# A change to a kernel

A Trainium2 kernel in raw Bass for eight cores. Each change is traced through the code before it is run; then its result is given, and at the end why.

## The inputs

From the reference program:

~~~python
kernel_name = 'mk_seq_postln_d1_jaxref_1024_168f1f'
def setup_inputs(seed: int = 0):
    np.random.seed(seed)
    _w = jnp.asarray
    def _L0_attn_setup():
        import jax, jax.numpy as jnp
        import numpy as np
        EMBED_DIM = 1024
        NUM_HEADS = 16
        HEAD_DIM = EMBED_DIM // NUM_HEADS
        def _kernel_exp(x):
            return jnp.exp(x - jnp.max(x, axis=-1, keepdims=True))
        key = jax.random.key(seed)
        ks = jax.random.split(key, 9)
        s = 1.0 / np.sqrt(EMBED_DIM)
        inp = {'x': jax.random.normal(ks[0], (4, 8192, EMBED_DIM), dtype=jnp.float32)}
        for i, name in enumerate(['q', 'k', 'v', 'o']):
            inp[f'W{name}'] = jax.random.uniform(ks[1 + 2 * i], (EMBED_DIM, EMBED_DIM), jnp.float32, -s, s)
            inp[f'b{name}'] = jax.random.uniform(ks[2 + 2 * i], (EMBED_DIM,), jnp.float32, -s, s)
        return inp
    _L0_attn_in = _L0_attn_setup()
    def _L0_ffn_setup():
        import jax, jax.numpy as jnp
        import numpy as np
        EPS = 1e-05
        def _quantize(W):
            gamma = jnp.mean(jnp.abs(W))
            return jnp.clip(jnp.round(W / (gamma + EPS)), -1.0, 1.0)
        key = jax.random.key(seed)
        k_x, k_w1, k_b1, k_w2, k_b2 = jax.random.split(key, 5)
        n_embd = 1024
        d_ff = 4 * n_embd
        B, S = (4, 4096)
        bound1 = 1.0 / np.sqrt(n_embd)
        bound2 = 1.0 / np.sqrt(d_ff)
        x = jax.random.normal(k_x, (B, S, n_embd), dtype=jnp.float32)
        W1 = jax.random.uniform(k_w1, (d_ff, n_embd), jnp.float32, -bound1, bound1)
        b1 = jax.random.uniform(k_b1, (d_ff,), jnp.float32, -bound1, bound1)
        W2 = jax.random.uniform(k_w2, (n_embd, d_ff), jnp.float32, -bound2, bound2)
        b2 = jax.random.uniform(k_b2, (n_embd,), jnp.float32, -bound2, bound2)
        return {'x': x, 'W1': W1, 'b1': b1, 'W2': W2, 'b2': b2}
    _L0_ffn_in = _L0_ffn_setup()
    _d = {
        "L0_attn_x": _L0_attn_in["x"],
        "L0_attn_Wq": _L0_attn_in["Wq"],
        "L0_attn_bq": _L0_attn_in["bq"],
        "L0_attn_Wk": _L0_attn_in["Wk"],
        "L0_attn_bk": _L0_attn_in["bk"],
        "L0_attn_Wv": _L0_attn_in["Wv"],
        "L0_attn_bv": _L0_attn_in["bv"],
        "L0_attn_Wo": _L0_attn_in["Wo"],
        "L0_attn_bo": _L0_attn_in["bo"],
        "L0_ffn_W1": _L0_ffn_in["W1"],
        "L0_ffn_b1": _L0_ffn_in["b1"],
        "L0_ffn_W2": _L0_ffn_in["W2"],
        "L0_ffn_b2": _L0_ffn_in["b2"],
    }
    _x0 = _d["L0_attn_x"]
    _d["L0_attn_x"] = jax.random.normal(jax.random.fold_in(jax.random.key(seed), 1), (16, 2048, 1024), dtype=_x0.dtype)
    del _x0
    return _d
~~~

## The kernel

This version passes the check below. Parts that the changes do not touch are left out, as marked.

~~~python
import numpy as np
import concourse.bass as bass
import concourse.mybir as mybir
from concourse.bass_utils import run_bass_kernel_spmd
from concourse.alu_op_type import AluOpType
F32 = mybir.dt.float32
BF16 = mybir.dt.bfloat16
F16 = mybir.dt.float16
F8 = mybir.dt.float8e4
AF = mybir.ActivationFunctionType
AX = mybir.AxisListType
OP = AluOpType
NCORES = 8
NSEQ = 2
S = 2048
D = 1024
# ... lines 17 to 26 left out
NS = 8
# ... lines 28 to 38 left out
AT_W = 1376
AT_WV = AT_W + 57344
AT_X = AT_WV + 57344
AT_KV = AT_X + 31744
# ... lines 43 to 82 left out
def gams(m, slot):
# ... lines 84 to 88 left out
    if m >= NS:
# ... lines 90 to 103 left out
def build_program():
# ... lines 105 to 129 left out
    def stack(at, end, specs):
        got, open_ = {}, []
        if at:
            g = nc.sbuf_tensor(f"pad{at}_{specs[0][0]}", [128, at // 4], F32)
            g.__enter__()
            open_.append(g)
        size = at
        for name, shape, dt in specs:
            g = nc.sbuf_tensor(name, shape, dt)
            got[name] = g.__enter__()
            open_.append(g)
            size += -(-int(np.prod(shape[1:])) * {F32: 4, BF16: 2, F16: 2, F8: 1}[dt] // 32) * 32
        assert size <= end, (specs[0][0], size, end)
        for g in reversed(open_):
            g.__exit__(None, None, None)
        return got
    def two(m, name):
        return [m[name + "0"], m[name + "1"]]
    m = stack(AT_COM, AT_W, [("ident", [128, 128], F32), ("b1_c", [128, F4C], F32), ("db1", [128, NJ], F32),
                              ("thr", [128, 4], F32), ("gsum2", [2, 1], F32), ("epsc", [128, 1], F32),
                              ("ksrow", [8, 128], F32), ("bmx", [1, 1], F32), ("hs", [128, 2], F32)])
    ident, b1_c, db1, thr, gsum2, epsc, ksrow, bmx, hs = (
        m[n] for n in ("ident", "b1_c", "db1", "thr", "gsum2", "epsc", "ksrow", "bmx", "hs"))
    m = stack(AT_X, AT_KV, [("xa0", [128, NP, 128], F32), ("xb0", [128, NP, 128], F32),
                            ("xa1", [128, NP, 128], F32), ("xb1", [128, NP, 128], F32)] +
              [(f"xS{i}", [128, 4, 128], F32) for i in (1, 2, 3, 4)] + [("xlo", [128, 7, 4, 128], BF16)])
    xa, xb, xlo = two(m, "xa"), two(m, "xb"), m["xlo"]
    xS1, xS2, xS3, xS4 = (m[f"xS{i}"] for i in (1, 2, 3, 4))
    m = stack(AT_KV, AT_RA, [("kv0", [128, 8 * 129], F32), ("kv1", [128, 8 * 129], F32)])
    kvacc = two(m, "kv")
    def x_hi(w, i):
        if i in (0, 4):
            return cut(xa[w % 2], "p c (t two) -> p c t two")[:, i:i + 4, :, 1]
        if i == 5:
            return cut(xb[w % 2], "p c (t two) -> p c t two")[:, 4:8, :, 1]
        return cut({1: xS2, 2: xS3, 3: xS1, 6: xS4}[i], "p c (t two) -> p c t two")[:, :, :, 1]
    wkT_ = stack(AT_W, AT_WV, [("wkT_", [128, 7, 2, 4, 512], BF16)])["wkT_"]
    wvT_ = stack(AT_WV, AT_X, [("wvT_", [128, 7, 2, 4, 512], BF16)])["wvT_"]
    wbuf = {}
    for at, n in ((AT_WV + 8192, "q22"), (AT_WV + 24576, "q11"), (AT_WV + 40960, "q21")):
        m = stack(at, AT_X, [(f"wk{n}{p}", [128, 2, 512], F32) for p in (0, 1)])
        for p in (0, 1):
            wbuf["k", p, n] = m[f"wk{n}{p}"]
    m = stack(AT_RA, SB_END, [("kk0", [128, D], F32), ("kk1", [128, D], F32),
                              ("vp0", [128, 8 * 129], F32), ("vp1", [128, 8 * 129], F32),
                              ("bk_r", [128, D], F32), ("u2k", [128, 512], F32), ("u3k", [128, 512], F32),
                              ("u2v", [128, 512], F32), ("u3v", [128, 512], F32),
                              ("nmk0", [128, H], F32), ("nmk1", [128, H], F32), ("absps", [128, 80], F32),
                              ("wsl0", [128, D], F32), ("wsl1", [128, D], F32), ("scr0", [128, D], F8),
                              ("qout0", [128, 8, 512], F8), ("wring", [128, 4, 2, 512], BF16),
                              ("wt1", [128, 512], F32), ("wt2", [128, 512], F32)])
    kk, vp, nmk, wsl = two(m, "kk"), two(m, "vp"), two(m, "nmk"), two(m, "wsl")
    bk_r, u2k, u3k, u2v, u3v, absps = (m[n] for n in ("bk_r", "u2k", "u3k", "u2v", "u3v", "absps"))
    scr0, wring, wt1, wt2 = (m[n] for n in ("scr0", "wring", "wt1", "wt2"))
    qout = [m["qout0"]]
    at_wsl = AT_RA + 8192 + 8256 + 4096 + 8192 + 128 + 320
    m = stack(AT_RA + 8192 + 8256 + 4096, at_wsl, [("wkq120", [128, 2, 512], F32), ("wkq121", [128, 2, 512], F32)])
    wbuf["k", 0, "q12"], wbuf["k", 1, "q12"] = m["wkq120"], m["wkq121"]
    m = stack(at_wsl, SB_END, [(f"wv{n}0", [128, 2, 512], F32) for n in W_RAW] +
              [("wvq111", [128, 2, 512], F32), ("wvq121", [128, 2, 512], F32), ("xk", [128, 4, 128], BF16)])
    for n in W_RAW:
        wbuf["v", 0, n] = m[f"wv{n}0"]
    wbuf["v", 1, "q11"], wbuf["v", 1, "q12"], xk = m["wvq111"], m["wvq121"], m["xk"]
    wbuf["v", 1, "q21"] = stack(AT_KV, AT_RA, [("wvq211", [128, 2, 512], F32)])["wvq211"]
    wbuf["v", 1, "q22"] = stack(AT_KV + 4128, AT_RA, [("wvq221", [128, 2, 512], F32)])["wvq221"]
    wagain = {"q12": wbuf["v", 0, "q11"], "q22": wbuf["v", 0, "q22"], "q21": wbuf["v", 0, "q21"]}
    for w in "kv":
        for p in (0, 1):
            for t, n in (("t1", "q11"), ("t3", "q12"), ("t2", "q22"), ("n4", "q21")):
                wbuf[w, p, t] = wagain[n] if w == "v" and p and n != "q11" else wbuf[w, p, n]
    gsl = [stack(AT_KV + 4128, AT_RA, [("gsl0", [128, D], F32)])["gsl0"],
           stack(at_wsl + 8192 + 1024, SB_END, [("gsl1", [128, D], F32)])["gsl1"],
           stack(at_wsl + 20480, SB_END, [("gsl2", [128, D], F32)])["gsl2"]]
    m = stack(at_wsl + 8192 + 1024 + 4096, SB_END, [("bv_r", [128, D], F32), ("qout1", [128, 8, 512], F8)])
    bv_r = m["bv_r"]
    qout.append(m["qout1"])
    wqT_ = stack(AT_W, AT_WV, [("wqT_", [128, 7, 2, 4, 512], BF16)])["wqT_"]
    m = stack(AT_WV, AT_X, [("wo0", [128, 2, D], BF16), ("wo1", [128, 2, D], BF16),
                            ("qb0", [128, D], F32), ("qb1", [128, D], F32),
                            ("qs0", [128, D], F32), ("qs1", [128, D], F32),
                            ("mh", [128, NP, D], BF16), ("ml", [128, NP, D], BF16)])
    wo, qb, qs, mh, ml = two(m, "wo"), two(m, "qb"), two(m, "qs"), m["mh"], m["ml"]
    m = stack(AT_RA, SB_END, [("bq_r", [128, D], F32), ("ksrep", [128, D], F32),
                              ("u2q", [128, 512], F32), ("u3q", [128, 512], F32),
                              ("qTh0", [128, NP, 128], BF16), ("qTh1", [128, NP, 128], BF16),
                              ("qTl0", [128, NP, 128], BF16), ("qTl1", [128, NP, 128], BF16),
                              ("bo_r", [128, D], F32), ("xt0", [128, D], F32), ("xt1", [128, D], F32),
                              ("x10", [128, D], F32), ("x11", [128, D], F32),
                              ("x1T0", [128, NP, 128], F32), ("x1T1", [128, NP, 128], F32),
                              ("kvTh", [128, NP, 128], BF16), ("kvTl", [128, NP, 128], BF16),
                              ("junk", [128, D], BF16), ("nma0", [128, H], F32), ("nma1", [128, H], F32),
                              ("den0", [128, H], F32), ("den1", [128, H], F32), ("lnt", [128, 16], F32)])
    bq_r, ksrep, bo_r, u2q, u3q = (m[n] for n in ("bq_r", "ksrep", "bo_r", "u2q", "u3q"))
    qTh, qTl, xt, x1, x1T, nm, den = (two(m, n) for n in ("qTh", "qTl", "xt", "x1", "x1T", "nma", "den"))
    kvTh, kvTl, junk, lnt = (m[n] for n in ("kvTh", "kvTl", "junk", "lnt"))
    m = stack(AT_RA + 32768, SB_END, [(f"wox{i}", [128, 2, D], BF16) for i in range(4)])
    wox = [m[f"wox{i}"] for i in range(4)]
    m = stack(AT_KV, AT_RA, [("wok0", [128, 2, D], BF16), ("wok1", [128, 2, D], BF16)])
    wok = two(m, "wok")
    def wo_at(si, pr):
        if si == 0:
            return wox[pr - 2] if 2 <= pr < 6 else wo[pr % 2]
        return (wo[0], wo[1], wok[0], wok[1])[pr % 4]
    m = stack(AT_W, AT_B1, [("xq0", [128, 4, 256], F32), ("xq1", [128, 4, 256], F32),
                             ("xq2", [128, 4, 256], F32), ("xq3", [128, 4, 256], F32),
                             ("tT1", [128, 4, 256], F32), ("tT2", [128, 4, 256], F32),
                             ("tT3", [128, 4, 256], F32), ("tN4", [128, 4, 256], F32),
                             ("boph0", [128, 7, 4, 256], BF16), ("bopl0", [128, 7, 4, 256], F16),
                             ("s1p0", [128, 256], F32), ("s1p1", [128, 256], F32),
                             ("u2p0", [128, 256], F32), ("u2p1", [128, 256], F32)])
    xq = [m[f"xq{i}"] for i in range(4)]
    tT1, tT2, tT3, tN4 = m["tT1"], m["tT2"], m["tT3"], m["tN4"]
    boph, bopl, s1p, u2p = [m["boph0"]], [m["bopl0"]], two(m, "s1p"), two(m, "u2p")
    m = stack(AT_B1, AT_RB, [("w1s", [128, NJ, 7, 4, 128], F8),
                               ("u3p0", [128, 256], F32), ("u3p1", [128, 256], F32)])
    w1s, u3p = m["w1s"], two(m, "u3p")
    m = stack(AT_RB, SB_END, [(f"st{q}{b}", [128, 2, 4, 128], F32) for q in (11, 12, 21, 22) for b in (0, 1)] +
              [("boph1", [128, 7, 4, 256], BF16), ("bopl1", [128, 7, 4, 256], F16),
               ("vsl0", [128, D], F32), ("vsl1", [128, D], F32),
               ("vout0", [128, 8, 512], F8), ("vout1", [128, 8, 512], F8), ("vscr", [128, D], F8)])
    st11, st12, st21, st22 = (two(m, f"st{q}") for q in (11, 12, 21, 22))
    boph.append(m["boph1"])
    bopl.append(m["bopl1"])
    vsl, vout, vscr = two(m, "vsl"), two(m, "vout"), m["vscr"]
    at_bop1 = AT_RB + 32768
    at_vsl = at_bop1 + 28672
    m = stack(AT_W, AT_W + 61440, [("fA11", [128, NJ, 128], F32), ("fA21", [128, NJ, 128], F32),
                                     ("fA220", [128, NJ, 128], F32), ("fS1", [128, NJ, 128], F32),
                                     ("fS2", [128, NJ, 128], F32), ("fS3", [128, NJ, 128], F32),
                                     ("lA11", [128, NJ, 128], F16), ("lS2", [128, NJ, 128], F16),
                                     ("lS1", [128, NJ, 128], F16)])
    fA11, fA21, fA22, fS1, fS2, fS3 = m["fA11"], m["fA21"], [m["fA220"]], m["fS1"], m["fS2"], m["fS3"]
    lA11, lS2, lS1 = m["lA11"], m["lS2"], m["lS1"]
    m = stack(AT_B1, AT_B1 + 57344, [("w2b", [128, 5, NJ, 512], F8), ("fA12", [128, NJ, 128], F32),
                                     ("fS4", [128, NJ, 128], F32)])
    w2b, fA12, fS4 = m["w2b"], m["fA12"], m["fS4"]
    m = stack(AT_B1 + 57344, AT_RB, [("junk2", [128, D], BF16), ("lS3", [128, NJ, 128], F16),
                                       ("lnt2", [128, 16], F32)])
    junk2, lS3, lnt2 = m["junk2"], m["lS3"], m["lnt2"]
    m = stack(AT_RB, at_bop1, [("ra0", [128, D], F32), ("ra1", [128, D], F32),
                                 ("rb0", [128, D], F32), ("rb1", [128, D], F32),
                                 ("fA221", [128, NJ, 128], F32),
                                 ("lA12", [128, NJ, 128], F16), ("lS4", [128, NJ, 128], F16)])
    ra, rb, lA12, lS4 = two(m, "ra"), two(m, "rb"), m["lA12"], m["lS4"]
    fA22.append(m["fA221"])
    m = stack(at_bop1, at_vsl, [("lA22", [128, NJ, 128], F16), ("s1u0", [128, 512], F32), ("s1u1", [128, 512], F32),
# ... lines 276 to 279 left out
    w2a = stack(at_vsl, SB_END, [("w2a", [128, 2, NJ, 512], F8)])["w2a"]
# ... lines 281 to 301 left out
    d_wo6, d_gsl = mk("d_wo6"), mks("d_gsl", 2)
# ... lines 303 to 311 left out
    t_kvt, t_m, t_qtr, t_o, t_x1 = mk("t_kvt"), mk("t_m"), mk("t_qtr"), mk("t_o"), mk("t_x1")
# ... lines 313 to 323 left out
    v_kvt, v_ml, v_qd, v_qn, v_qTl = (mk(f"v_{n}") for n in ("kvt", "ml", "qd", "qn", "qTl"))
# ... lines 325 to 375 left out
    def sync_program(e):
        def load_x(w):
            si, i = divmod(w % NM, NS)
# ... lines 379 to 401 left out
        def load_wo(si, prs):
            for pr in prs:
                if si == 0 and pr >= 6:
                    e.wait_ge(t_m, 2 * (pr - 5))
                elif si == 1 and pr < 2:
                    e.wait_ge(t_m, 2 * (pr + 7))
                elif si == 1 and pr < 4:
                    e.wait_ge(t_kvt, 4)
                elif si == 1:
                    e.wait_ge(t_m, 16 + 2 * (pr - 3))
# ... lines 412 to 487 left out
        for m in range(NM):
            if m >= 1:
                load_x(m + 1)
            if m == NS:
# ... lines 492 to 500 left out
            if m >= NS:
                for q in range(4 * (m - NS) + 2, min(4 * (m - NS) + 6, 2 * NJ)):
# ... lines 503 to 536 left out
        for n in range(NM):
# ... lines 538 to 546 left out
            if n == NS:
                load_wo(1, range(4, NP))
            if n == NS - 1:
# ... lines 550 to 617 left out
    def tensor_program(e):
# ... lines 619 to 668 left out
        def v_product(m, i):
# ... lines 670 to 674 left out
            elif i == 3 and m > 2:
                e.wait_ge(v_ve, n_ve(m - 1, 5))
                if m == NS:
# ... lines 678 to 720 left out
        def k_sums(si):
            e.wait_ge(v_kva, 24 * (si + 1))
            e.wait_ge(v_ve, n_ve(NS * (si + 1) - 1, 5))
# ... lines 724 to 741 left out
        def merged(si, ks):
            e.wait_ge(v_kvt, 2 * si + 2)
            for k in ks:
                pr, hf = divmod(k, 2)
                n = 16 * si + k
                if si and k in (0, 2):
                    e.wait_ge(v_o, 4 * (NS - 1) + k + 2)
                elif si and k == 8:
                    e.wait_ge(s_x1T, 4 * NS)
# ... lines 751 to 764 left out
                e.matmul(bank[:, :], kvTl[:, pr, :], wo_at(si, pr)[:, 0, cols], start=False, stop=True).then_inc(t_m, 1)
        def q_transposed(n, r):
# ... lines 767 to 771 left out
            elif n == NS:
# ... lines 773 to 784 left out
        def o_proj(n, r):
            si = n // NS
# ... lines 787 to 792 left out
            for c in range(NP):
                if n % NS == 0 and c in (0, NP - 1):
# ... lines 795 to 808 left out
        def x1_transposed(n, r, banks):
# ... lines 810 to 812 left out
            for rr in range(2):
                for k in range(4):
                    c = 4 * rr + k
                    last = e.transpose(banks[rr][:, k * 128:(k + 1) * 128],
                                       x1[r][:, c * 128:(c + 1) * 128], ident[:])
# ... lines 818 to 906 left out
        for m in range(1, NM):
            for i in range(7):
# ... lines 909 to 911 left out
                if i == 3 and m == NS:
                    e.wait_ge(v_ve, n_ve(NS - 1, 5))
# ... lines 914 to 918 left out
                if i == 4 and m == NS:
# ... lines 920 to 925 left out
        for n in range(NM):
# ... lines 927 to 950 left out
            if n == NS + 1:
# ... lines 952 to 957 left out
            if n == NS:
# ... lines 959 to 970 left out
    def scalar_program(e):
# ... lines 972 to 1017 left out
        def kv_hi(si):
            if si:
                e.wait_ge(t_m, 16)
# ... lines 1021 to 1028 left out
        def m_hi(si, ks):
            if si:
                e.wait_ge(t_o, 2 * NS)
            for k in ks:
                pr, hf = divmod(k, 2)
                if k == 14 and si == 0:
                    q_hi(0, 0)
                e.wait_ge(t_m, 16 * si + k + 1)
                e.activation(mh[:, pr, hf * 512:hf * 512 + 512], mbank[k % 4][:, :], AF.Identity).then_inc(s_mh, 1)
# ... lines 1038 to 1064 left out
        def q_start(n):
            e.wait_ge(t_x, 7 * (NM + n) + 1)
            if n:
                e.wait_ge(v_qe, 6 * n)
            else:
                e.wait_ge(t_kv, NM)
            e.activation(u2q[:], p0[:, :], AF.Identity).then_inc(s_qs1, 1)
# ... lines 1072 to 1074 left out
        def q_hi(n, r):
            for rr in range(2):
                e.wait_ge(t_qtr, 4 * n + 2 * r + rr + 1)
                if n:
                    e.wait_ge(t_o, 2 * (n - 1) + r + 1)
                e.activation(qTh[r][:, 4 * rr:4 * rr + 4, :].rearrange("p a b -> p (a b)"),
                             q_banks(n, r)[rr][:, :], AF.Identity).then_inc(s_qTh, 1)
# ... lines 1082 to 1094 left out
        def ln1_sum(n, b):
            k = 2 * n + b
            e.wait_ge(v_o, 2 * k + 2)
            e.activation(junk[:], x1[b][:], AF.Identity, accum_out=lnt[:, b:b + 1]).then_inc(s_ln1, 1)
        def ln1_rest(n, b):
            k = 2 * n + b
            e.wait_ge(v_ln1, 2 * k + 2)
            e.activation(junk[:], x1[b][:], AF.Square, scale=D ** -0.5, bias=lnt[:, 4 + b:5 + b],
# ... lines 1103 to 1111 left out
            e.activation(x1[b][:], x1[b][:], AF.Identity, bias=lnt[:, 12 + b:13 + b],
# ... lines 1113 to 1163 left out
                         accum_out=lnt2[:, 6:7]).then_inc(s_ln2, 1)
            e.wait_ge(v_ln2, 4 * u + 3)
            e.activation(lnt2[:, 8:10], lnt2[:, 6:8], AF.Ln).then_inc(s_ln2, 1)
            e.wait_ge(s_ln2, 8 * u + 5)
            e.activation(lnt2[:, 10:12], lnt2[:, 8:10], AF.Exp, scale=-0.5).then_inc(s_ln2, 1)
            e.wait_ge(v_ln2, 4 * u + 4)
            e.activation(rb[b][:], rb[b][:], AF.Identity, bias=lnt2[:, 13:14], scale=lnt2[:, 11:12]).then_inc(s_ln2, 1)
            e.activation(ra[b][:], ra[b][:], AF.Identity, bias=lnt2[:, 12:13], scale=lnt2[:, 10:11]).then_inc(s_ln2, 1)
        for w in "kv":
            for n in W_RAW:
                w_hi(w, 0, n)
                w_hi(w, 1, n)
        k_exp(0, 0)
        k_exp(0, 1)
        v_block(0, 0)
        v_block(0, 1)
        w_hi("k", 0, "t2")
        w_hi("k", 1, "t2")
        v_block(0, 2)
        w_hi("k", 0, "t3")
        w_hi("k", 1, "t3")
        v_block(0, 3)
        w_hi("k", 0, "t1")
        w_hi("k", 1, "t1")
        k_start(1)
        side(0, 7)
        w_hi("k", 0, "n4")
        w_hi("k", 1, "n4")
        for slot in range(4):
            side(1, slot)
        k_exp(1, 0)
        k_exp(1, 1)
        for slot in range(4, 7):
            side(1, slot)
        w_hi("v", 0, "t1")
        w_hi("v", 0, "t2")
        v_block(1, 0)
        w_hi("v", 0, "n4")
        w_hi("v", 0, "t3")
        v_block(1, 1)
        v_block(1, 2)
        v_block(1, 3)
        side(1, 7)
        for m in range(2, NM):
            side(m, 0)
            k_start(m)
            side(m, 1)
            if m == 2:
                w_hi("v", 1, "t2")
                w_hi("v", 1, "t3")
                w_hi("v", 1, "t1")
                w_hi("v", 1, "n4")
            side(m, 2)
            side(m, 3)
            k_exp(m, 0)
            v_start(m)
            k_exp(m, 1)
            side(m, 4)
            side(m, 5)
            side(m, 6)
# ... lines 1224 to 1241 stand in the diff
                x1_turned(n - 2, 0)
                x1_turned(n - 2, 1)
# ... lines 1244 to 1249 stand in the diff
                if n == NM - 1:
                    x_operand_hi(0, 0)
                ln1_rest(n - 1, 0)
            if n == 2:
                kv_hi(1)
        q_hi(NM - 1, 0)
        q_hi(NM - 1, 1)
        x_operand_hi(0, 1)
        ln1_sum(NM - 2, 1)
        ln1_rest(NM - 2, 1)
        for i in range(2, 7):
            x_operand_hi(0, i)
        x1_turned(NM - 2, 0)
        ln1_sum(NM - 1, 0)
        ln1_rest(NM - 1, 0)
        x1_turned(NM - 2, 1)
        for P in range(NPAIR):
            g, j = divmod(P, NJ)
            if P in (2, 4):
                x1_turned(NM - 1, P // 2 - 1)
            f1_start(P)
            if P == 0:
                ln1_sum(NM - 1, 1)
            elif P == 1:
                ln1_rest(NM - 1, 1)
            late = 3 if g == 0 else 0
            if g + 1 < NG and j - late in (2, 4, 6, 7, 8, 9, 10):
                x_operand_hi(g + 1, (2, 4, 6, 7, 8, 9, 10).index(j - late))
            f1_rest(P)
        for u in range(NU):
            b = u % 2
            if u:
                ln2_sums(u - 1)
            e.wait_ge(t_u, 7 * u + 1)
            if u >= 2:
                e.wait_ge(v_u, 9 * (u - 2) + 1)
            e.activation(s1u[b][:], PB[4 * b][:, :], AF.Identity).then_inc(s_us1, 1)
            if u:
                ln2_rest(u - 1)
        s, v, c = 8 * (NU - 1), 4 * (NU - 1), 9 * (NU - 1)
        e.wait_ge(v_u, c + 7)
        e.activation(junk2[:], rb[1][:], AF.Identity, accum_out=lnt2[:, 1:2]).then_inc(s_ln2, 1)
        e.wait_ge(v_ln2, v + 2)
        e.activation(junk2[:], rb[1][:], AF.Square, scale=LN2_SQ, bias=lnt2[:, 5:6],
                     accum_out=lnt2[:, 7:8]).then_inc(s_ln2, 1)
        e.wait_ge(v_ln2, v + 3)
        e.activation(lnt2[:, 9:10], lnt2[:, 7:8], AF.Ln).then_inc(s_ln2, 1)
        e.wait_ge(s_ln2, s + 3)
        e.activation(lnt2[:, 11:12], lnt2[:, 9:10], AF.Exp, scale=-0.5).then_inc(s_ln2, 1)
        e.wait_ge(v_ln2, v + 4)
        e.activation(rb[1][:], rb[1][:], AF.Identity, bias=lnt2[:, 13:14], scale=lnt2[:, 11:12]).then_inc(s_ln2, 1)
        e.wait_ge(v_u, c + 8)
        e.activation(junk2[:, 0:512], ra[1][:, 0:512], AF.Identity, accum_out=lnt2[:, 0:1]).then_inc(s_ln2, 1)
        e.wait_ge(v_ln2, v + 6)
        e.activation(junk2[:, 0:512], ra[1][:, 0:512], AF.Square, scale=LN2_SQ, bias=lnt2[:, 4:5],
                     accum_out=lnt2[:, 6:7]).then_inc(s_ln2, 1)
        e.wait_ge(v_u, c + 9)
        e.activation(junk2[:, 512:1024], ra[1][:, 512:1024], AF.Identity, accum_out=lnt2[:, 1:2]).then_inc(s_ln2, 1)
        e.wait_ge(s_ln2, s + 8)
# ... lines 1309 to 1319 left out
    def vector_program(e):
# ... lines 1321 to 1502 left out
        def side(m, slot):
# ... lines 1504 to 1522 left out
            q = 4 * (m - NS)
            if m == NS + 1:
                kv_bias(0, slot)
            if m == NS and slot >= 4:
                q1_lt(q + slot - 4)
                q1_tern(q + slot - 4)
            elif m > NS and slot % 2 == 0:
                q1_lt(q + slot // 2)
            elif m > NS:
# ... lines 1532 to 1596 left out
        def kv_add(m):
            kva = kvacc[m // NS]
            e.wait_ge(t_kv, m + 1)
            for k, (bank, n) in enumerate(((p4, 387), (p5, 387), (p6, 258))):
                dst = kva[:, 387 * k:387 * k + n]
                if m % NS == 0:
# ... lines 1603 to 1615 left out
        def ks_row(si):
            e.wait_ge(t_kst, si + 1)
            if si:
                e.wait_ge(d_kso, 16 * si)
            e.tensor_copy(ksrow[:, :], p7[0:8, 0:128]).then_inc(v_ksr, 1)
        def kv_lo(si):
            banks = (p2, p3) if si else (p6, p7)
            for rr in range(2):
                e.wait_ge(s_kvt, 2 * si + rr + 1)
                e.scalar_tensor_tensor(kvTl[:, 4 * rr:4 * rr + 4, :].rearrange("p a b -> p (a b)"),
                                       banks[rr][:, :], 1.0,
                                       kvTh[:, 4 * rr:4 * rr + 4, :].rearrange("p a b -> p (a b)"),
                                       op0=OP.mult, op1=OP.subtract).then_inc(v_kvt, 1)
        def m_lo(si, ks):
            for k in ks:
                pr, hf = divmod(k, 2)
                cols = slice(hf * 512, hf * 512 + 512)
                if k == 14 and si == 0:
                    q_lo(0, 0)
                e.wait_ge(s_mh, 16 * si + k + 1)
                e.scalar_tensor_tensor(ml[:, pr, cols], mbank[k % 4][:, :], 1.0, mh[:, pr, cols],
                                       op0=OP.mult, op1=OP.subtract).then_inc(v_ml, 1)
        def q_u2(n):
            e.wait_ge(t_x, 7 * (NM + n) + 2)
            e.wait_ge(s_qs1, n + 1)
            add(u2q[:], p1[:, :], u2q[:]).then_inc(v_qe, 1)
        def q_u3(n):
            e.wait_ge(t_x, 7 * (NM + n) + 3)
            e.wait_ge(v_qe, 6 * n + 1)
            add(u3q[:], p2[:, :], u2q[:]).then_inc(v_qe, 1)
        def q_c22(n):
            e.wait_ge(t_x, 7 * (NM + n) + 4)
            e.wait_ge(v_qe, 6 * n + 2)
            add(qb[0][:, 512:1024], p3[:, :], u3q[:]).then_inc(v_qe, 1)
        def q_c11(n):
            e.wait_ge(t_x, 7 * (NM + n) + 5)
            if n == 0:
                e.wait_ge(d_bkvq, 48)
            add(qb[1][:, 0:512], p0[:, :], bq_r[:, 0:512]).then_inc(v_qe, 1)
        def q_c21(n):
            e.wait_ge(t_x, 7 * (NM + n) + 6)
            add(qb[0][:, 0:512], p1[:, :], u3q[:]).then_inc(v_qe, 1)
        def q_c12(n):
            e.wait_ge(t_x, 7 * (NM + n) + 7)
            add(qb[1][:, 512:1024], p3[:, :], u2q[:]).then_inc(v_qe, 1)
        def q_bias(n, r):
            e.wait_ge(v_qe, 6 * n + (6 if r else 5))
            cols = slice(512 * r, 1024)
            e.tensor_tensor(qb[r][:, cols], qb[r][:, cols], bq_r[:, cols], op=OP.add).then_inc(v_qm, 1)
        def q_max(n, r):
            k = 2 * n + r
            e.wait_ge(v_qm, 3 * k + 1)
            e.tensor_reduce(one(nm[r]), heads(qb[r]), axis=AX.X, op=OP.max, negate=True).then_inc(v_qm, 1)
            e.wait_ge(v_qm, 3 * k + 2)
            if n:
                e.wait_ge(t_qtr, 4 * (n - 1) + 2 * r + 2)
            e.tensor_tensor(heads(qs[r]), heads(qb[r]), one(nm[r]).broadcast_to([128, H, HD]),
                            op=OP.add).then_inc(v_qm, 1)
        def q_norm(n, r):
            k = 2 * n + r
# ... lines 1676 to 1682 stand in the diff
            e.wait_ge(v_qd, 4 * k + 2)
            e.tensor_scalar(den[r][:], den[r][:], EPS_DEN, None, op0=OP.add).then_inc(v_qd, 1)
            e.wait_ge(v_qd, 4 * k + 3)
            e.reciprocal(den[r][:], den[r][:]).then_inc(v_qd, 1)
            e.wait_ge(v_qd, 4 * k + 4)
            e.tensor_tensor(heads(qs[r]), heads(qs[r]), one(den[r]).broadcast_to([128, H, HD]),
                            op=OP.mult).then_inc(v_qn, 1)
        def q_lo(n, r):
            for rr in range(2):
                e.wait_ge(s_qTh, 4 * n + 2 * r + rr + 1)
                e.scalar_tensor_tensor(qTl[r][:, 4 * rr:4 * rr + 4, :].rearrange("p a b -> p (a b)"),
                                       q_banks(n, r)[rr][:, :], 1.0,
                                       qTh[r][:, 4 * rr:4 * rr + 4, :].rearrange("p a b -> p (a b)"),
                                       op0=OP.mult, op1=OP.subtract).then_inc(v_qTl, 1)
        def o_out(n, r):
            e.wait_ge(t_o, 2 * n + r + 1)
            e.wait_ge(g_xt, 2 * n + r + 1)
            if n:
                e.wait_ge(t_x1, 4 * (n - 1) + 2 * r + 2)
                e.wait_ge(d_x1b[r], 16 * n)
            for hf in range(2):
                cols = slice(512 * hf, 512 * hf + 512)
                add(x1[r][:, cols], PB[4 + 2 * r + hf][:, :], xt[r][:, cols]).then_inc(v_o, 1)
        def ln1_mean(n, r):
            k = 2 * n + r
            e.wait_ge(s_ln1, 6 * k + 1)
            e.tensor_scalar(lnt[:, 2 + r:3 + r], lnt[:, r:r + 1], -1.0 / D, None, op0=OP.mult).then_inc(v_ln1, 1)
            e.tensor_scalar(lnt[:, 4 + r:5 + r], lnt[:, r:r + 1], -(D ** -1.5), None, op0=OP.mult).then_inc(v_ln1, 1)
        def x_operand(g, k):
            if k in (0, 1, 3, 6):
                if k == 0:
                    e.wait_ge(d_xq[0], 16 * (g + 1))
                    e.wait_ge(d_xq[1], 16 * (g + 1))
                    e.tensor_tensor(tT1[:], xq[1][:], xq[0][:], op=OP.subtract).then_inc(v_xt, 1)
                elif k == 1:
                    e.wait_ge(d_xq[3], 16 * (g + 1))
                    e.wait_ge(v_xt, 4 * g + 1)
                    e.tensor_tensor(tT2[:], xq[3][:], tT1[:], op=OP.subtract).then_inc(v_xt, 1)
                elif k == 3:
                    e.tensor_tensor(tT3[:], xq[3][:], xq[1][:], op=OP.subtract).then_inc(v_xt, 1)
                else:
                    e.wait_ge(d_xq[2], 16 * (g + 1))
                    e.wait_ge(v_xt, 4 * g + 2)
                    e.tensor_tensor(tN4[:], xq[2][:], tT2[:], op=OP.subtract).then_inc(v_xt, 1)
            else:
                i = (2, 4, 5, 7, 8, 9, 10).index(k)
                src = (xq[0], tT2, tT3, tT1, xq[2], tN4, xq[3])[i]
                e.wait_ge(s_xo, 7 * g + i + 1)
                if g == 1 and i == 4:
                    for b in range(2):
                        e.wait_ge(d_x1b[b], 16 * NT)
                        e.wait_ge(d_x1t[b], 16 * NT)
                e.tensor_tensor(bopl[g % 2][:, i, :, :], src[:], boph[g % 2][:, i, :, :],
                                op=OP.subtract).then_inc(v_xo, 1)
        def f1_out(P):
            b = P % 2
            bt, jj = divmod(P, 4)
            k1, k64, k7, k5 = PB[4 * b:4 * b + 4]
            def st(a):
                return a[bt % 2][:, :, jj, :]
# ... lines 1743 to 1970 left out
        for m in range(2, NM):
# ... lines 1972 to 1983 left out
            if m == NS:
# ... lines 1985 to 1993 left out
            kv_add(m - 1)
            if m == NS:
                gamma_ends()
            k_c11(m)
            side(m, 3)
            k_c21(m)
            k_bias(m, 0)
            k_max(m, 0)
            k_c12(m)
            k_bias(m, 1)
            k_max(m, 1)
            if m == NS:
                ks_row(0)
            x_lo(m + 1, 0)
            if m == NS:
                thresholds()
                hidden_scale()
            side(m, 4)
            v_u2(m)
            x_sum(m + 1, 3)
            side(m, 5)
            v_u3(m)
            x_lo(m + 1, 2)
            x_sum(m + 1, 1)
            v_c22(m)
            x_sum(m + 1, 2)
            x_lo(m + 1, 1)
            x_lo(m + 1, 3)
            side(m, 6)
            x_lo(m + 1, 4)
            v_c21(m)
            side(m, 7)
        v_c12(NM - 1)
        x_late(NM)
        w = NM + 1
        q_u2(0)
        q_u3(0)
        kv_add(NM - 1)
        for pr in range(8):
            kv_bias(1, pr)
        q_c22(0)
        ks_row(1)
        q_c11(0)
        x_lo(w, 0)
        x_sum(w, 3)
        x_lo(w, 2)
        x_sum(w, 1)
        x_sum(w, 2)
        x_lo(w, 1)
        x_lo(w, 3)
        q_c21(0)
        q_bias(0, 0)
        q_max(0, 0)
        q_c12(0)
        x_lo(w, 4)
        x_lo(w, 5)
        x_sum(w, 4)
        x_lo(w, 6)
        q_bias(0, 1)
        q_max(0, 1)
# ... lines 2054 to 2063 stand in the diff
        q_norm(0, 1)
        q_bias(1, 0)
        q_max(1, 0)
        q_lo(0, 1)
        q_bias(1, 1)
        q_max(1, 1)
        x_lo(w, 0)
        x_sum(w, 3)
        x_lo(w, 2)
        x_sum(w, 1)
        x_sum(w, 2)
        x_lo(w, 1)
# ... lines 2076 to 2084 stand in the diff
        for n in range(2, NM):
            w = NM + n + 1
# ... lines 2087 to 2093 stand in the diff
                x_lo(w, 0)
            ln1_mean(n - 2, 1)
            q_u2(n)
            q_u3(n)
            if more:
                x_sum(w, 3)
                x_lo(w, 2)
            q_lo(n - 1, 0)
            q_c22(n)
            q_lo(n - 1, 1)
            q_c11(n)
            if more:
                x_sum(w, 1)
                x_sum(w, 2)
                x_lo(w, 1)
                x_lo(w, 3)
            q_c21(n)
            q_bias(n, 0)
            q_max(n, 0)
            q_c12(n)
            if n == NS + 1:
                m_lo(1, range(8, 16))
            q_bias(n, 1)
            q_max(n, 1)
            if more:
                x_lo(w, 4)
                x_lo(w, 5)
            q_norm(n, 0)
            if more:
                x_sum(w, 4)
                x_lo(w, 6)
            q_norm(n, 1)
            o_out(n - 1, 0)
            if n == NM - 1:
                x_operand(0, 0)
            ln1_mean(n - 1, 0)
        x_operand(0, 1)
        x_operand(0, 2)
        q_lo(NM - 1, 0)
        o_out(NM - 2, 1)
        q_lo(NM - 1, 1)
        ln1_mean(NM - 2, 1)
        for k in range(3, 11):
            x_operand(0, k)
        o_out(NM - 1, 0)
        ln1_mean(NM - 1, 0)
        o_out(NM - 1, 1)
        for P in range(NPAIR):
            g, j = divmod(P, NJ)
            f1_out(P)
            if P == 0:
                ln1_mean(NM - 1, 1)
            late = 3 if g == 0 else 0
            if g + 1 < NG and 2 <= j - late <= 12:
                x_operand(g + 1, j - late - 2)
            for k in w2steps[P]:
                quant_w2(k)
            if g == NG - 1:
                if j == 4:
                    h_a11(0)
# ... lines 2154 to 2168 left out
            if u:
                c12_out(u - 1)
            h_a12(u)
            if u:
                ln2_mean(u - 1)
            h_s4(u)
            h_s4_lo(u)
            u2_out(u)
            if u:
                ln2_var(u - 1)
            if nxt:
                h_a11(u + 1)
            u3_out(u)
            if u:
                ln2_shift(u - 1)
            if nxt:
                h_s3(u + 1)
                h_s3_lo(u + 1)
            c22_out(u)
            if nxt:
                h_s1(u + 1)
                h_s2(u + 1)
                h_s2_lo(u + 1)
            c21_out(u)
            if nxt:
                h_s1_lo(u + 1)
                h_a22(u + 1)
            else:
                last_rb()
            c11_out(u)
        last_ra()
    def gpsimd_program(e):
        def zero_blocks(si):
            kva = kvacc[si]
            e.wait_ge(v_kvb, 8 * (si + 1))
            e.wait_ge(g_qc, 4 * NJ if si else 24)
            for pr in range(8):
                col = pr * 129
                n = 16 * si + 2 * pr
                if n:
                    e.wait_ge(g_kvz, n)
                e.memset(kva[0:64, col + 64:col + 128], 0.0).then_inc(g_kvz, 1)
                e.wait_ge(g_kvz, n + 1)
                e.memset(kva[64:128, col:col + 64], 0.0).then_inc(g_kvz, 1)
            e.wait_ge(g_kvz, 16 * (si + 1))
        def store_ksum(si):
            e.wait_ge(v_ksr, si + 1)
            e.dma_start(out=ksum_hbm[si, :].rearrange("(a b) -> a b", a=8), in_=ksrow[:, :]).then_inc(d_kso, 16)
        def w1_sums(j):
            qo = qout[j % 2]
            e.wait_ge(v_qt, 2 * j + 2)
            e.tensor_tensor(qo[:, W1_S1, :], qo[:, W1_A21, :], qo[:, W1_A22, :], op=OP.add, saturate=False).then_inc(g_qc, 1)
            e.tensor_tensor(qo[:, W1_S3, :], qo[:, W1_A11, :], qo[:, W1_A21, :], op=OP.subtract, saturate=False).then_inc(g_qc, 1)
            e.wait_ge(g_qc, 4 * j + 1)
            e.tensor_tensor(qo[:, W1_S2, :], qo[:, W1_S1, :], qo[:, W1_A11, :], op=OP.subtract, saturate=False).then_inc(g_qc, 1)
            e.wait_ge(g_qc, 4 * j + 3)
            e.tensor_tensor(qo[:, W1_S4, :], qo[:, W1_A12, :], qo[:, W1_S2, :], op=OP.subtract, saturate=False).then_inc(g_qc, 1)
            e.wait_ge(g_qc, 4 * j + 4)
            e.dma_start(out=w1t[j, :, :, :], in_=qo[:, 1:8, :]).then_inc(d_w1t[j % 2], 16)
        def xt_bias(n, r):
# ... lines 2229 to 2234 stand in the diff
            e.dma_start(out=x1bd[token_tile(n, r), :, :], in_=x1[r][:]).then_inc(d_x1b[r], 16)
        def store_x1T(n, r):
            t = token_tile(n, r)
            e.wait_ge(s_x1T, 4 * n + 2 * r + 2)
            e.dma_start(out=x1td[t // 4, :, :, 128 * (t % 4):128 * (t % 4) + 128], in_=x1T[r][:]).then_inc(d_x1t[r], 16)
        def add_b2(u):
            b = u % 2
            if u == 0:
                e.wait_ge(d_b1o2, 48)
            e.wait_ge(d_rb[b], 16 * (u // 2 + 1))
            e.tensor_tensor(rb[b][:], rb[b][:], b2_r[:], op=OP.add).then_inc(g_res, 1)
            e.wait_ge(d_ra[b], 16 * (u // 2 + 1))
            e.tensor_tensor(ra[b][:], ra[b][:], b2_r[:], op=OP.add).then_inc(g_res, 1)
        def store_h(bt):
            g, jb = divmod(bt, 4)
            for q, st, done, n, sem in ((0, st11, s_h11, 4 * bt + 4, d_h11), (3, st22, s_h22, 4 * bt + 4, d_h22),
                                        (1, st21, s_h21, 4 * bt + 4, d_h21), (2, st12, v_f, 20 * bt + 20, d_h12)):
                e.wait_ge(done, n)
                e.dma_start(out=hd[g, q, :, :, 4 * jb:4 * jb + 4, :].rearrange("s p j t -> p s j t"),
                            in_=st[bt % 2][:]).then_inc(sem[bt % 2], 16)
        e.memset(ident[:], 0.0).then_inc(g_con, 1)
        e.wait_ge(g_con, 1)
        e.affine_select(out=ident[:], in_=ident[:], compare_op=OP.not_equal, fill=1.0, base=0,
                        pattern=[[-1, 128]], channel_multiplier=1).then_inc(g_con, 1)
        for k in range(2):
            e.wait_ge(g_con, 2 + k)
            e.memset(vp[k][:].rearrange("p (a b) -> p a b", b=129)[:, :, 128:129], 1.0).then_inc(g_con, 1)
        e.wait_ge(g_con, 4)
        e.memset(epsc[:], EPS_LN).then_inc(g_con, 1)
        for n in range(28):
            c, i = divmod(n, 7)
            e.wait_ge(v_qwl, n + 1)
            e.dma_start(out=wqd[i, :, :, c, :], in_=wring[:, n % 4, :, :]).then_inc(d_wqs[n % 4], 16)
        for k in range(NP):
            b = k % 2
            e.wait_ge(v_wol, k + 1)
            e.dma_start(out=wod[k, :, :, :],
                        in_=wring[:, 2 * b:2 * b + 2, :, :].rearrange("p h a b -> p h (a b)")).then_inc(d_wos[b], 16)
        e.wait_ge(v_gfin, 3)
        e.dma_start(out=gam_hbm[0:2, :], in_=gsum2[:, :]).then_inc(d_gam, 16)
        e.wait_ge(v_bmx, 2)
        e.dma_start(out=gam_hbm[2:3, :], in_=bmx[:, :]).then_inc(d_gam, 16)
        store_ksum(0)
        for j in range(6):
            w1_sums(j)
        zero_blocks(0)
        for j in range(6, NJ):
            w1_sums(j)
        zero_blocks(1)
        store_ksum(1)
        xt_bias(0, 0)
        xt_bias(0, 1)
        for n in range(NM):
            more = n + 1 < NM
            if more:
                xt_bias(n + 1, 0)
            store_x1(n, 0)
            if more:
                xt_bias(n + 1, 1)
            store_x1(n, 1)
# ... lines 2295 to 2389 left out
~~~

## The check

Each version is built for the chip and then run in the instruction-level simulator with its race detector on. The run must end, and the outputs must be finite and agree with the reference within bounds. A version can fail by a data race, a semaphore race, a deadlock, NaN or inf, wrong values, a read of memory that it has not written, or a refusal by the build. The simulator fills memory that was never written with NaN and refuses most reads of bytes that still belong to an earlier tile.

## Change 1, to the kernel above

~~~diff
--- before.py
+++ after.py
@@ -1224,18 +1224,22 @@
             v_c11(m)
             side(m, 7)
         for n in range(NM):
+            if n == NS + 1:
+                m_hi(1, range(8))
             if n >= 2:
                 ln1_sum(n - 2, 1)
-            if n == NS + 1:
-                m_hi(1, range(8))
-            q_start(n)
+            if n != 1:
+                q_start(n)
+            if n == 2:
+                q_hi(1, 0)
+                q_hi(1, 1)
             if n >= 2:
                 ln1_rest(n - 2, 1)
             if n == 1:
                 kv_hi(0)
                 m_hi(0, range(16))
                 q_hi(0, 1)
-            elif n:
+            elif n > 2:
                 q_hi(n - 1, 0)
                 q_hi(n - 1, 1)
             if n >= 2:
@@ -1244,6 +1248,8 @@
             if n == NS + 1:
                 m_hi(1, range(8, 16))
             q_exp(n, 0)
+            if n == 0:
+                q_start(1)
             q_exp(n, 1)
             if n:
                 ln1_sum(n - 1, 0)
@@ -1676,7 +1682,7 @@
             e.wait_ge(s_qexp, k + 1)
             if n % NS == 0:
                 e.wait_ge(d_ksr, 16 * (n // NS + 1))
-            prod = x1[1] if k == 1 else qb[r]
+            prod = qb[r] if n else x1[r]
             e.tensor_tensor(prod[:], qs[r][:], ksrep[:], op=OP.mult).then_inc(v_qd, 1)
             e.wait_ge(v_qd, 4 * k + 1)
             e.tensor_reduce(one(den[r]), heads(prod), axis=AX.X, op=OP.add).then_inc(v_qd, 1)
@@ -2054,10 +2060,10 @@
         w += 1
         q_u2(1)
         q_u3(1)
+        q_c22(1)
+        kv_lo(0)
         q_norm(0, 0)
-        q_c22(1)
         q_c11(1)
-        kv_lo(0)
         q_c21(1)
         q_c12(1)
         m_lo(0, range(16))
@@ -2076,9 +2082,10 @@
         x_lo(w, 3)
         q_norm(1, 0)
         o_out(0, 0)
-        ln1_mean(0, 0)
         x_lo(w, 4)
         x_lo(w, 5)
+        o_out(0, 1)
+        ln1_mean(0, 0)
         q_norm(1, 1)
         x_sum(w, 4)
         x_lo(w, 6)
@@ -2087,7 +2094,8 @@
             more = n + 1 < NM
             if n == 3:
                 kv_lo(1)
-            o_out(n - 2, 1)
+            if n > 2:
+                o_out(n - 2, 1)
             if n == NS + 1:
                 m_lo(1, range(8))
             if more:
@@ -2229,6 +2237,7 @@
             e.wait_ge(d_xt[r], 16 * (n + 1))
             if n == 0:
                 e.wait_ge(d_b1o2, 32)
+                e.wait_ge(t_m, 1)
             e.tensor_tensor(xt[r][:], xt[r][:], bo_r[:], op=OP.add).then_inc(g_xt, 1)
         def store_x1(n, r):
             e.wait_ge(s_ln1, 6 * (2 * n + r + 1))
~~~

### Trace

1. The diff, in order.
 - Scalar: at n == NS+1, `m_hi(1, range(8))` goes ahead of `ln1_sum(n - 2, 1)`. It touches mbank, mh, t_m, t_o and s_mh.
 - Scalar: `q_start(1)` leaves trip 1 and sits between `q_exp(0, 0)` and `q_exp(0, 1)`. It touches p0, u2q and s_qs1.
 - Scalar: `q_hi(1, 0)` and `q_hi(1, 1)` run before `ln1_rest(0, 1)` at n = 2.
 - Vector `q_norm`: `prod` becomes x1[0] for k = 0. It stays x1[1] for k = 1 and qb[r] for n >= 1.
 - Vector: `q_c22(1)` and `kv_lo(0)` go ahead of `q_norm(0, 0)`.
 - Vector: `o_out(0, 1)` goes ahead of `ln1_mean(0, 0)` and `q_norm(1, 1)`, and is dropped from trip n = 2.
 - Pool: `xt_bias(0, r)` also waits for `t_m` >= 1.

2. Scalar `m_hi(1, range(8))`. It waits t_o >= 16 and t_m from 17 to 24. `merged(1, k)` waits v_o >= 4*7+2 = 30 for k = 0 and 32 for k = 2. The value 32 comes from `o_out(7, 1)`, which vector trip n = 9 issues before `m_lo(1, range(8))`. Does that `o_out` need the delayed `ln1_sum(7, 1)`? Its waits are t_o >= 16, g_xt, t_x1 >= 4*6+4 = 28 and d_x1b[1] >= 112, all about block 6 or earlier, or about o_proj(7). The vector wait on that sum is `ln1_mean(7, 1)`, after `m_lo`. No cycle shows.

3. `q_start(1)` early. It waits t_x >= 7*(NM+1)+1 and v_qe >= 6, then overwrites u2q. Who still reads the old u2q? `q_u3(0)` and `q_c12(0)` do. q_c12(0) is the sixth v_qe increment, so 6 covers both. Vector reaches q_c12(0) before `q_max(0, 1)`, which q_exp(0, 1) needs in any case. The PE side of t_x is partly left out. Nothing printed ties it to q_exp(0, 1).

4. `q_hi(1, r)` at n = 2. Its waits are t_qtr >= 4+2r+rr+1 and t_o >= r+1. The second protects qTh[r] from o_proj(0). It used to stand two calls later on the same engine, and `ln1_rest(0, 1)` produces nothing that q_hi needs. It closes.

5. The `q_norm` operand. With `q_c22(1)` now first, qb[0][:, 512:1024] holds block 1's data, so the product of block 0 can no longer use qb[0]. This explains the move to x1[0]. Who else owns the bytes of x1[0] at this time? The stack at AT_RA adds up as follows:
 - bq_r 0 to 4096
 - ksrep to 8192
 - u2q to 10240
 - u3q to 12288
 - qTh0, qTh1, qTl0, qTl1, each 8*128*2 = 2048, to 20480
 - bo_r to 24576
 - xt0 to 28672
 - xt1 to 32768
 - x10 32768 to 36864
 - x11 36864 to 40960

 The other stack starts with `m = stack(AT_RA + 32768, SB_END, [(f"wox{i}", [128, 2, D], BF16) ...`, each 2*1024*2 = 4096 bytes. So wox0 occupies exactly the bytes of x10, and wox1 those of x11.

6. Who reads wox0? `wo_at(0, pr)` returns `wox[pr - 2] if 2 <= pr < 6`, so pr = 2 is wox0. `merged(0, ks)` at k = 4 and k = 5 (pr = 2) uses it as the moving operand. Its two halves of Wo rows feed the merged matrix of sequence 0.

7. Is `q_norm(0, 0)` after merged k = 5? In the old order, k = 1 used x1[1] = wox1, but only after `m_lo(0, range(16))`. That call waits s_mh >= 16, hence t_m >= 16, so all of merged(0) was over. In the new order vector issues q_c22(1), kv_lo(0), q_norm(0, 0), q_c11(1), q_c21(1), q_c12(1), m_lo(0). The waits in front of the write are s_qexp >= 1 and d_ksr >= 16. s_qexp's first increment comes from scalar `q_exp(0, 0)` in trip 0, ahead of `kv_hi(0)` and `m_hi(0, ...)`. The ksrep load cannot depend on merged(0): formerly q_norm(0, 0) stood before kv_lo(0), and `merged(0)` starts with `e.wait_ge(v_kvt, 2)`, so such a dependence would have deadlocked the passing version. Neither wait orders the write after any t_m.

8. Is the write perhaps before the load of wox0, and harmless? The load lies in `load_wo(0, ...)`; for si = 0 and pr = 2 the printed branches add no wait. Its call site is left out. A harmless order would require the load to wait for q_norm(0, 0), and the sync program is unchanged from a version where that q_norm never touched these bytes. The DMA write of wox0 and the vector write of x1[0] thus have no printed semaphore between them. The Trainium skill's DMA page says only the full completion count means that the data landed; vector takes no wait on the Wo load before q_norm(0, 0).

9. The PE side. kv_lo(0) raises v_kvt to 2 just before q_norm(0, 0), which frees merged(0) on the tensor queue. Matmuls k = 0 to 3 use wo0 and wo1. For k = 4, bank mbank[0] must be emptied by `m_lo(0, 0)`, which vector reaches only after q_norm(0, 0). The exact wait is in lines left out. If it is v_ml, the PE's read comes after the write and can meet qs*ksrep bits in place of the bf16 weights. The architecture page of the Trainium skill calls unsynchronised concurrent access to one memory by two engines a real hazard.

10. x1[1] at k = 1 stays after m_lo(0), so wox1 is dead there. `o_out(0, 1)` writes x1[1] after q_norm(0, 1), whose reduce has finished by its own v_qd wait. It waits t_o >= 2 and g_xt >= 2, and n = 0 takes no older-block waits. The count of v_o stays in order: 1 to 4. `ln1_sum(0, 1)` waits v_o >= 4. This closes.

11. Pool `t_m >= 1`. xt_bias(0, 0) is delayed until the first merged matmul. Pool has finished store_ksum(1) by then and merged(0) needs nothing later from Pool. No cycle shows. It does not touch x1[0].

12. `kv_lo(0)` early waits s_kvt >= 2, from scalar kv_hi(0) in trip 1. Before it scalar needs only q_exp(0, 1), fed by q_max(0, 1), already issued. No deadlock shows.

13. Weighing. The x10/wox0 overlap is the only fault found, and it stands on every schedule. The load of wox0 and q_norm(0, 0)'s write touch the same 4096 bytes per partition without an order, which the race detector should meet before the outputs are compared. A refused read of wox0, whose bytes then belong to x10, is the runner-up if hidden waits order the load first. The forecast is a data race on x1[0]/wox0.

Verdict before the run: it fails with a data race (chance of passing: 4 in 100).

### Result

The version failed with a data race.

~~~text
RaceCondition: Single-core race (core 0)
WRITE(x10) without proper synchronization with prior op WRITE(wox0) that updates d_wo6 to 48, but this WRITE only waited on d_wo6 >= 0. The prior op is SDMA packets on HWDGE queue of SP (qSPDynamicHW) engines 0,1,2,3,4,5,6,7,8,9,10,11,12,13,14,15 (#186 on engine 0).
Prior Instruction I-385 :  SP DMACopy out=[dt.bfloat16@wox0_set:[[2048, 128], [1, 2048]]] in=[dt.bfloat16@wod_set+524288:[[2048, 128], [1, 2048]]] queue=qSPDynamicHW mode=Copy oob_is_err=True cce_op=AluOpType.bypass single_packet=False ant_dge_precooked=True  update:S[d_wo6]+=16
Current Instruction I-21998 : DVE TensorTensor out=[dt.float32@x10_set:[[1024, 128], [1, 1024]]] in=[dt.float32@qs0_set:[[1024, 128], [1, 1024]], dt.float32@ksrep_set:[[1024, 128], [1, 1024]]] op=AluOpType.mult  update:S[v_qd]++1
~~~

## Trying a fix

Steps 5 to 8 found it: I-21998 is `q_norm(0, 0)` writing x10 over wox0; I-385 is the SP load that brings d_wo6 to 48. `q_c22(1)` already occupies qb[0], so the product needs other scratch: the bytes of ml, idle until `m_lo(0, ...)`.

~~~diff
--- before.py
+++ after.py
@@ -210,4 +210,5 @@
                             ("mh", [128, NP, D], BF16), ("ml", [128, NP, D], BF16)])
     wo, qb, qs, mh, ml = two(m, "wo"), two(m, "qb"), two(m, "qs"), m["mh"], m["ml"]
+    prod0 = stack(AT_WV + 40960, AT_X, [("prod0", [128, D], F32)])["prod0"]
     m = stack(AT_RA, SB_END, [("bq_r", [128, D], F32), ("ksrep", [128, D], F32),
                               ("u2q", [128, 512], F32), ("u3q", [128, 512], F32),
@@ -1683,5 +1684,5 @@
             if n % NS == 0:
                 e.wait_ge(d_ksr, 16 * (n // NS + 1))
-            prod = qb[r] if n else x1[r]
+            prod = qb[r] if n else (prod0, x1[1])[r]
             e.tensor_tensor(prod[:], qs[r][:], ksrep[:], op=OP.mult).then_inc(v_qd, 1)
             e.wait_ge(v_qd, 4 * k + 1)
~~~

ml starts 40960 bytes into the AT_WV stack, so `prod0` takes its first 4096 bytes and fits. The last V products, which read wvT_ there, should precede the Q products vector has waited for. `m_lo` rewrites the bytes after the reduce, which the v_qd wait covers. The order of `q_c22(1)` and `kv_lo(0)` stays. The remaining risk is a deadlock in left-out tensor lines, mainly around the earlier `o_out(0, 1)`. Chance of passing: 74 in 100.

The patched version passed the check.

The run confirms that the product of `q_norm(0, 0)` may use the start of ml and that no deadlock appears in the earlier `o_out(0, 1)`; the patched version was not run on a chip. The patch cures the fault: it keeps the moved calls and adds no wait, only 4096 reused bytes per partition. That the V products precede the write rested on left-out lines.

## Why change 1 failed

A write to a buffer that overlays another must be ordered against what lives there: after its load and last read, or before its load, which must then wait until the scratch is done with. The stacks' layout shows the overlay, and the detector's message the missing order after the load. Before the change, k = 0 used `qb[0]`, and k = 1 touched x11 only after `m_lo(0, range(16))`.

On a chip the weights could be overwritten before k = 4 and 5 read them (likely, not run). The Trainium skill calls unsynchronised access by two engines a hazard.

The trace in hindsight. The forecast before the run was right, by the right cause. Steps 5 to 8 decided it. The message settles step 8's doubt: vector had no wait on the load before the write.

Step 2 is false in "all about block 6 or earlier, or about o_proj(7)": `g_xt` >= 16 is counted by Pool's `xt_bias(7, 1)`, of block 7, which stands behind `store_x1(6, 0)` and not behind `ln1_sum(7, 1)`. Step 4 is false in "It used to stand two calls later": only `ln1_rest(0, 1)` stood between, so one call. Step 12 is false in "scalar needs only q_exp(0, 1)": `q_exp(0, 0)` and the moved `q_start(1)`, which waits for t_x and v_qe >= 6, also come first. Step 7 is incomplete in "The waits in front of the write are s_qexp >= 1 and d_ksr >= 16": those are the waits of `q_norm(0, 0)` itself, and on the same queue `q_c22(1)` and `kv_lo(0)`, with its `s_kvt` waits up to 2, now also stand in front. `merged(0, ...)` starts only after `kv_lo(0)`, so these waits cannot order the write after any `t_m`. None of this changes the finding.

Step 9's v_ml branch rested on left-out lines and stays open. The hidden PE order in step 3 rested on left-out lines too; the patched version keeps that move and passes, so it does not deadlock there. No second fault showed.

To carry over. When a scratch result is redirected to another buffer, add up the byte offsets of every stack that overlays it, and check that the write is ordered against whatever lives there: after its load and last read, or, with the scratch's own use over first, before the next load or write of those bytes. `prod0` is of both kinds: it comes after the last read of wvT_ and before the first write of ml.
